# Two GNN layers: normalised graph convolution, then edge-conditioned message passing

A Trainium2 kernel in raw Bass, and a series of changes to it. Each change is traced through the code, then its result is given.

SP loads the edge indices, node features and weights; the vector engine and the tensor engine re-lay the indices, count the edges per node and test whether each superblock of T * P edges falls in a 64-node window. Each layer walks NSB superblocks in slots `k` of U = 4. SP loads indices, Pool gathers rows from a DRAM table, the vector engine builds one-hot windows, and PE multiplies them into a PSUM window that the vector engine adds into `acc`. Layer 1 also transposes edge features, adds the projected parts and applies Relu before the scatter. Explicit semaphores order dependent steps: `link` serialises dependent vector instructions through `s_v`, `s_pad`, `s_rawf` and `s_pass` order setup steps across engines, and `rows_free`, `idx_in`, `gathered` and `summed` recycle the slots.

## The inputs

The reference program's inputs, by name, type and shape:

~~~text
x: float32 [6250, 64]
src: int32 [200000]
dst: int32 [200000]
edge_attr_64: float32 [200000, 64]
L0_gnn_W: float32 [64, 64]
L0_gnn_b: float32 [64]
L1_gnn_msg_W1: float32 [192, 64]
L1_gnn_msg_b1: float32 [64]
L1_gnn_msg_W2: float32 [64, 64]
L1_gnn_msg_b2: float32 [64]
L1_gnn_upd_W1: float32 [128, 64]
L1_gnn_upd_b1: float32 [64]
L1_gnn_upd_W2: float32 [64, 64]
L1_gnn_upd_b2: float32 [64]
~~~

## The kernel

This version passes the check below.

~~~python
import concourse.bass as bass
from concourse import mybir
from concourse.alu_op_type import AluOpType as ALU
from contextlib import ExitStack
def gnn_two_layers(nc: bass.Bass, x, src, dst, edge_x, l0_w, l0_b, msg_w1, msg_b1, msg_w2, msg_b2,
                   upd_w1, upd_b1, upd_w2, upd_b2, out):
    f32, i32, bf16 = mybir.dt.float32, mybir.dt.int32, mybir.dt.bfloat16
    ACT = mybir.ActivationFunctionType
    AX = mybir.AxisListType.X
    N, D = x.shape
    E = src.shape[0]
    P = 128
    NB = 50
    NP = NB * P
    NFULL, NREST = N // P, N % P
    T = 8
    SB = T * P
    NSB = -(-E // SB)
    U = 4
    NIT = NSB // U
    assert NSB % U == 0 and NP >= N + 64
    CH = -(-E // (P * P))
    COLS = CH * P
    W = 64
    PASSES = -(-N // W)
    HI = 50
    LN_EPS = 1e-5
    src_dram = nc.dram_tensor("src_by_tile", (P, COLS), i32, kind="Internal").ap()
    g_dram = nc.dram_tensor("g_rows", (NP, D), f32, kind="Internal").ap()
    a_dram = nc.dram_tensor("a_rows", (NP, D), f32, kind="Internal").ap()
    b_dram = nc.dram_tensor("b_rows", (NP, D), f32, kind="Internal").ap()
    cnt_dram = nc.dram_tensor("count_by_node", (NB, P), f32, kind="Internal").ap()
    def wide(ap, axis, n):
        shape = list(ap.shape)
        shape[axis] = n
        return ap.broadcast_to(shape)
    ctx = ExitStack()
    with ctx:
        def sb(name, shape, dt=f32):
            return ctx.enter_context(nc.sbuf_tensor(name, shape, dt))
        def sem(name):
            return ctx.enter_context(nc.semaphore(name))
        ident = sb("ident", [P, P])
        first_row = sb("first_row", [P, P])
        ones = sb("ones", [P, P])
        iota_w = sb("iota_w", [P, W])
        iota_hist = sb("iota_hist", [P, P], bf16)
        eps_t = sb("eps_t", [P, 1])
        w_l0 = sb("w_l0", [D, D])
        b_l0 = sb("b_l0", [P, D])
        w_ab = sb("w_ab", [P, 2 * D])
        b_msg1 = sb("b_msg1", [P, D])
        w_msg2 = sb("w_msg2", [D + 1, D])
        w_upd1 = sb("w_upd1", [P, D])
        b_upd1 = sb("b_upd1", [D, 1])
        w_upd2 = sb("w_upd2", [D + 1, D])
        raw = sb("raw", [P, CH, P], i32)
        rawf = sb("rawf", [P, CH, P])
        srci = sb("srci", [P, COLS], i32)
        dstf = sb("dstf", [P, COLS])
        rel = sb("rel", [P, NSB, T])
        tmp_e = sb("tmp_e", [P, NSB, T])
        base_fast = sb("base_fast", [P, NSB])
        base = sb("base", [P, NSB])
        base_i = sb("base_i", [1, NSB], i32)
        base_pass = sb("base_pass", [P, NSB])
        bad = sb("bad", [P, 1])
        general = sb("general", [P, 1])
        fast = sb("fast", [P, 1])
        passes_i = sb("passes_i", [1, 1], i32)
        X = sb("X", [P, NB, D])
        H = sb("H", [P, NB + 1, D])
        Y = sb("Y", [P, NB, D])
        Z = sb("Z", [P, NB, D])
        hT = sb("hT", [P, NB * P])
        dlo, dhi = hT[:, 0:COLS], hT[:, COLS:2 * COLS]
        dsti = hT[:, 2 * COLS:3 * COLS].bitcast(i32)
        acc = sb("acc", [D + 1, NP])
        s1 = sb("s1", [P, NB])
        mean = sb("mean", [P, NB])
        s2 = sb("s2", [P, NB])
        std = sb("std", [P, NB])
        rstd = sb("rstd", [P, NB])
        cnt = sb("cnt", [P, NB])
        cntT = sb("cntT", [NB, P])
        dis = sb("dis", [P, NB])
        idx = sb("idx", [P, U, T], i32)
        rows = sb("rows", [P, U, T, D])
        eo = sb("eo", [P, U, T, 2 * D])
        wb = sb("wb", [P, U, D])
        eoT = sb("eoT", [P, 2, T, P])
        msg = sb("msg", [P, 2, T, D])
        one_lo = sb("one_lo", [P, 2, T, P], bf16)
        one_hi = sb("one_hi", [P, 2, T, HI], bf16)
        zeros = sb("zeros", [P, P], bf16)
        psum = ctx.enter_context(nc.psum_tensor("psum", [P, 8, 512], f32))
        wT = hT
        s_const = sem("s_const")
        s_pad = sem("s_pad")
        s_raw = [sem("s_raw_dst"), sem("s_raw_src")]
        s_x = sem("s_x")
        s_wt = sem("s_wt")
        s_tab = sem("s_tab")
        s_v = sem("s_v")
        s_rawf = sem("s_rawf")
        s_tabT = sem("s_tabT")
        s_srci = sem("s_srci")
        s_srcd = sem("s_srcd")
        s_dst_ready = sem("s_dst_ready")
        s_lohi = sem("s_lohi")
        s_basep = sem("s_basep")
        s_bad = sem("s_bad")
        s_badp = sem("s_badp")
        s_mode = sem("s_mode")
        s_oh = sem("s_oh")
        s_hfree = sem("s_hfree")
        s_hist = sem("s_hist")
        s_var = [sem("s_var0"), sem("s_var1")]
        s_std = [sem("s_std0"), sem("s_std1")]
        s_hready = [sem("s_hready0"), sem("s_hready1")]
        s_tr = sem("s_tr")
        s_trc = sem("s_trc")
        s_mm = sem("s_mm")
        s_mmc = sem("s_mmc")
        s_cntT = sem("s_cntT")
        s_cntTc = sem("s_cntTc")
        s_cntd = sem("s_cntd")
        s_cntr = sem("s_cntr")
        s_gd = sem("s_gd")
        s_abd = sem("s_abd")
        s_stT = sem("s_stT")
        s_stc = sem("s_stc")
        s_gelu_in = sem("s_gelu_in")
        s_gelu = sem("s_gelu")
        s_deg = sem("s_deg")
        s_dsq = sem("s_dsq")
        s_dis = sem("s_dis")
        s_acc0 = sem("s_acc0")
        s_wc = sem("s_wc")
        s_pass = [sem("s_pass0"), sem("s_pass1")]
        s_pdone = [sem("s_pdone0"), sem("s_pdone1")]
        s_u1 = sem("s_u1")
        s_u1c = sem("s_u1c")
        s_u2 = sem("s_u2")
        s_u2c = sem("s_u2c")
        s_u3 = sem("s_u3")
        s_u3c = sem("s_u3c")
        s_aclr = sem("s_aclr")
        s_one_row = sem("s_one_row")
        s_turn = [sem("s_turn_pool"), sem("s_turn_sp"), sem("s_turn_dve")]
        s_out = sem("s_out")
        idx_in = [[sem(f"idx_in{l}_{k}") for k in range(U)] for l in range(2)]
        gathered = [[sem(f"gathered{l}_{k}") for k in range(U)] for l in range(2)]
        rows_free = [sem(f"rows_free{l}") for l in range(2)]
        onehot = [sem(f"onehot{l}") for l in range(2)]
        summed = [sem(f"summed{l}") for l in range(2)]
        acc_add = [sem(f"acc_add{l}") for l in range(2)]
        e_in = [sem(f"e_in{k}") for k in range(U)]
        b_in = [sem(f"b_in{k}") for k in range(U)]
        transposed = sem("transposed")
        eoT_ready = sem("eoT_ready")
        pre_done = sem("pre_done")
        added = sem("added")
        relu_done = sem("relu_done")
        E_ROWS = E // P - (CH - 1) * P
        E_REST = E - (E // P) * P
        src_v, dst_v = (t[0:(CH - 1) * P * P].rearrange("(c q e) -> q c e", q=P, e=P) for t in (src, dst))
        TAIL = E // P * P
        def edge_row0(s):
            return s * SB
        block = ctx.enter_context(nc.Block())
        @block.sync
        def _(sp):
            sp.wait_ge(s_pad, 1)
            for n, (view, t) in enumerate(((dst_v, dst), (src_v, src))):
                if n:
                    sp.wait_ge(s_rawf, 1)
                sp.dma_start(raw[:, 0:CH - 1, :], view).then_inc(s_raw[n], 16)
                sp.dma_start(raw[0:E_ROWS, CH - 1, :],
                             t[(CH - 1) * P * P:TAIL].rearrange("(q e) -> q e", e=P)).then_inc(s_raw[n], 16)
                sp.dma_start(raw[E_ROWS:E_ROWS + 1, CH - 1, 0:E_REST],
                             t[TAIL:E].rearrange("(q e) -> q e", q=1)).then_inc(s_raw[n], 16)
                if n == 0:
                    sp.wait_ge(s_pad, 2)
                    sp.dma_start(X[:, 0:NFULL, :], x[0:NFULL * P, :].rearrange("(b p) d -> p b d", p=P)).then_inc(s_x, 16)
                    sp.dma_start(X[0:NREST, NFULL, :], x[NFULL * P:N, :]).then_inc(s_x, 16)
                    for w_to, w_from in (
                            (w_l0[:, :], l0_w), (w_msg2[0:D, :], msg_w2), (w_msg2[D:D + 1, :], msg_b2.rearrange("(a d) -> a d", a=1)),
                            (w_upd1[:, :], upd_w1), (w_upd2[0:D, :], upd_w2), (w_upd2[D:D + 1, :], upd_b2.rearrange("(a d) -> a d", a=1)),
                            (b_upd1[:, :], upd_b1.rearrange("(d a) -> d a", a=1)),
                            (w_ab[D:2 * D, 0:D], msg_w1[0:D, :]), (w_ab[D:2 * D, D:2 * D], msg_w1[D:2 * D, :]),
                            (b_l0[:, :], wide(l0_b.rearrange("(a d) -> a d", a=1), 0, P)),
                            (b_msg1[:, :], wide(msg_b1.rearrange("(a d) -> a d", a=1), 0, P))):
                        sp.dma_start(w_to, w_from).then_inc(s_wt, 16)
                    for k in range(U):
                        sp.dma_start(wb[0:D, k, :], msg_w1[2 * D:3 * D, :]).then_inc(s_wc, 16)
            sp.wait_ge(s_srci, 1)
            sp.dma_start(src_dram, srci[:, :]).then_inc(s_srcd, 16)
            sp.wait_ge(s_srcd, 16)
            sp.wait_ge(s_cntTc, 1)
            sp.dma_start(cnt_dram, cntT[:, :]).then_inc(s_cntd, 16)
            sp.wait_ge(s_cntd, 16)
            sp.wait_ge(s_acc0, 1)
            sp.dma_start(acc[D:D + 1, :], cnt_dram.rearrange("(a b) p -> a (b p)", a=1)).then_inc(s_cntr, 16)
            sp.wait_ge(s_mmc, NB // T + 1)
            sp.dma_start(g_dram.rearrange("(b p) d -> p b d", p=P), Y[:, :, :]).then_inc(s_gd, 16)
            sp.wait_ge(s_mode, 1)
            passes = sp.value_load(passes_i[0:1, 0:1], min_val=1, max_val=PASSES)
            with sp.Fori(0, passes) as r:
                with sp.Fori(0, NIT) as i:
                    for k in range(U):
                        sp.wait_ge(rows_free[0], r * NSB + i * U + k + 1)
                        sp.dma_start(idx[:, k, :], src_dram[:, bass.ds((i * U + k) * T, T)]).then_inc(idx_in[0][k], 16)
            sp.wait_ge(s_mmc, 2 * (NB // T + 1))
            sp.dma_start(a_dram.rearrange("(b p) d -> p b d", p=P), Y[:, :, :]).then_inc(s_abd, 16)
            sp.dma_start(b_dram.rearrange("(b p) d -> p b d", p=P), Z[:, :, :]).then_inc(s_abd, 16)
            sp.wait_ge(s_abd, 32)
            def load_superblock(r, s, k, tiles, rest):
                sp.wait_ge(summed[1], r * NSB + s + 1)
                if rest is None:
                    for half in range(2):
                        sp.dma_start(eo[:, k, half * 4:half * 4 + 4, 0:D],
                                     edge_x[bass.ds(s * SB + half * 4 * P, 4 * P), :].rearrange("(t p) d -> p t d", p=P)
                                     ).then_inc(e_in[k], 16)
                else:
                    sp.dma_start(eo[:, k, 0:tiles, 0:D],
                                 edge_x[s * SB:s * SB + tiles * P, :].rearrange("(t p) d -> p t d", p=P)).then_inc(e_in[k], 16)
                    sp.dma_start(eo[0:rest, k, tiles, 0:D], edge_x[s * SB + tiles * P:E, :]).then_inc(e_in[k], 16)
                b0 = sp.value_load(base_i[0:1, bass.ds(s, 1)], min_val=0, max_val=NP - W)
                sp.dma_start(wb[D:2 * D, k, :], b_dram[bass.ds(b0, W), :]).then_inc(b_in[k], 16)
                sp.wait_ge(rows_free[1], r * NSB + s + 1)
                sp.dma_start(idx[:, k, :], src_dram[:, bass.ds(s * T, T)]).then_inc(idx_in[1][k], 16)
            with sp.Fori(0, passes) as r:
                sp.wait_ge(s_pass[1], r + 1)
                sp.sem_inc(s_turn[1], 1)
                with sp.Fori(0, NIT - 1) as i:
                    for k in range(U):
                        load_superblock(r, i * U + k, k, T, None)
                for k in range(U):
                    s = (NIT - 1) * U + k
                    left = E - s * SB
                    if left >= SB:
                        load_superblock(r, s, k, T, None)
                    else:
                        load_superblock(r, s, k, left // P, left % P)
            sp.wait_ge(s_u3c, NB // T + 1)
            sp.dma_start(out[0:NFULL * P, :].rearrange("(b p) d -> p b d", p=P), Y[:, 0:NFULL, :]).then_inc(s_out, 16)
            sp.dma_start(out[NFULL * P:N, :], Y[0:NREST, NFULL, :]).then_inc(s_out, 16)
            sp.wait_ge(s_out, 32)
            sp.wait_ge(s_cntr, 16)
            sp.wait_ge(s_gd, 16)
        @block.gpsimd
        def _(pool):
            nc.gpsimd.memset(ones[:, :], 1.0).then_inc(s_const, 1)
            nc.gpsimd.iota(iota_w[:, :], [[1, W]], base=0, channel_multiplier=0,
                           allow_small_or_imprecise_dtypes=True).then_inc(s_const, 1)
            nc.gpsimd.iota(iota_hist[:, :], [[1, P]], base=0, channel_multiplier=0,
                           allow_small_or_imprecise_dtypes=True).then_inc(s_const, 1)
            nc.gpsimd.memset(zeros[:, :], 0.0).then_inc(s_const, 1)
            pool.wait_ge(s_const, 1)
            nc.gpsimd.affine_select(out=ident[:, :], in_=ones[:, :], compare_op=ALU.is_equal, fill=0.0, base=0,
                                    pattern=[[-1, P]], channel_multiplier=1).then_inc(s_const, 1)
            nc.gpsimd.affine_select(out=first_row[:, :], in_=ones[:, :], compare_op=ALU.is_equal, fill=0.0, base=0,
                                    pattern=[[0, P]], channel_multiplier=1).then_inc(s_const, 1)
            nc.gpsimd.memset(base_pass[:, :], 0.0).then_inc(s_const, 1)
            nc.gpsimd.memset(eps_t[:, :], LN_EPS).then_inc(s_const, 1)
            pool.wait_ge(s_mode, 1)
            passes = pool.value_load(passes_i[0:1, 0:1], min_val=1, max_val=PASSES)
            for layer, table in ((0, g_dram), (1, a_dram)):
                if layer == 0:
                    pool.wait_ge(s_gd, 16)
                else:
                    pool.wait_ge(s_abd, 32)
                with pool.Fori(0, passes) as r:
                    with pool.Fori(0, NIT) as i:
                        for k in range(U):
                            pool.wait_ge(idx_in[layer][k], 16 * (r * NIT + i + 1))
                            pool.sem_inc(s_turn[0], 1)
                            for t in range(T):
                                pool.indirect_dma_start(out=rows[:, k, t, :], out_offset=None, in_=table,
                                                        in_offset=bass.IndirectOffsetOnAxis(ap=idx[:, k, t:t + 1], axis=0)
                                                        ).then_inc(gathered[layer][k], 16)
        @block.vector
        def _(dve):
            chain = [0]
            def link(ins):
                chain[0] += 1
                ins.then_inc(s_v, 1)
                dve.wait_ge(s_v, chain[0])
            V = nc.vector
            V.memset(raw[:, CH - 1, :], -1000).then_inc(s_pad, 1)
            V.memset(X[:, :, :], 0.0).then_inc(s_pad, 1)
            link(V.memset(H[:, :, :], 0.0))
            link(V.memset(acc[:, :], 0.0))
            V.memset(eo[:, :, :, :], 0.0).then_inc(s_acc0, 1)
            dve.wait_ge(s_const, 8)
            dve.wait_ge(s_raw[0], 48)
            link(V.tensor_copy(rawf[:, :, :], raw[:, :, :]))
            V.memset(raw[:, CH - 1, :], 0).then_inc(s_rawf, 1)
            for c in range(0, CH, 4):
                m = min(4, CH - c)
                dve.wait_ge(s_tabT, c // 4 + 1)
                link(V.tensor_copy(dsti[:, c * P:(c + m) * P], psum[:, c // 4, 0:m * P]))
                link(V.tensor_copy(dstf[:, c * P:(c + m) * P], psum[:, c // 4, 0:m * P]))
            V.memset(s1[:, :], 0.0).then_inc(s_dst_ready, 1)
            link(V.tensor_scalar(dsti[:, :], dsti[:, :], 127, None, ALU.bitwise_and))
            link(V.tensor_copy(dlo[:, :], dsti[:, :]))
            link(V.tensor_tensor(dhi[:, :], dstf[:, :], dlo[:, :], ALU.subtract))
            link(V.tensor_scalar(dhi[:, :], dhi[:, :], 1.0 / P, None, ALU.mult))
            with dve.Fori(0, NSB // 2) as i:
                for k in range(2):
                    dve.wait_ge(s_hfree, 2 * i + k + 1)
                    for t in range(T):
                        col = (2 * i + k) * T + t
                        V.tensor_scalar(one_lo[:, k, t, :], iota_hist[:, :], dlo[:, bass.ds(col, 1)], None, ALU.is_equal)
                        last = V.tensor_scalar(one_hi[:, k, t, :], iota_hist[:, 0:HI], dhi[:, bass.ds(col, 1)], None, ALU.is_equal)
                    last.then_inc(s_oh, 1)
            dve.wait_ge(s_raw[1], 48)
            V.tensor_copy(rawf[:, :, :], raw[:, :, :]).then_inc(s_rawf, 1)
            for c in range(0, CH, 4):
                m = min(4, CH - c)
                dve.wait_ge(s_tabT, (CH + 3) // 4 + c // 4 + 1)
                ins = V.tensor_copy(srci[:, c * P:(c + m) * P], psum[:, c // 4, 0:m * P])
            ins.then_inc(s_srci, 1)
            dve.wait_ge(s_basep, 1)
            link(V.tensor_copy(base_fast[:, :], psum[:, 5, 0:NSB]))
            dst3 = dstf[:, 0:NSB * T].rearrange("p (s t) -> p s t", t=T)
            fast3 = wide(base_fast[:, :].rearrange("p (s t) -> p s t", t=1), 2, T)
            link(V.tensor_tensor(rel[:, :, :], dst3, fast3, ALU.subtract))
            link(V.tensor_scalar(tmp_e[:, :, :], rel[:, :, :], float(W), None, ALU.is_ge))
            link(V.tensor_reduce(bad[:, :], tmp_e[:, :, :], mybir.AxisListType.XY, ALU.add))
            link(V.tensor_scalar(tmp_e[:, :, :], rel[:, :, :], 0.0, None, ALU.is_lt))
            link(V.scalar_tensor_tensor(tmp_e[:, :, :], dst3, 0.0, tmp_e[:, :, :], ALU.is_ge, ALU.mult))
            link(V.tensor_reduce(general[:, :], tmp_e[:, :, :], mybir.AxisListType.XY, ALU.add))
            V.tensor_tensor(bad[:, :], bad[:, :], general[:, :], ALU.add).then_inc(s_bad, 1)
            dve.wait_ge(s_badp, 1)
            link(V.tensor_scalar(general[:, :], psum[:, 6, 0:1], 0.5, None, ALU.is_ge))
            link(V.tensor_scalar(fast[:, :], general[:, :], -1.0, 1.0, ALU.mult, ALU.add))
            V.tensor_scalar(passes_i[:, :], general[0:1, :], float(PASSES - 1), 1.0, ALU.mult, ALU.add).then_inc(s_mode, 1)
            dve.wait_ge(s_hist, 1)
            link(V.tensor_copy(cnt[:, :], psum[:, 4, 0:NB]))
            V.tensor_scalar(s2[:, :], cnt[:, :], 1.0, None, ALU.add).then_inc(s_deg, 1)
            dve.wait_ge(s_dsq, 1)
            V.reciprocal(dis[:, :], std[:, :]).then_inc(s_dis, 1)
            dve.wait_ge(s_dis, 1)
            dve.wait_ge(s_cntT, 1)
            V.tensor_copy(cntT[:, :], psum[0:NB, 5, 0:P]).then_inc(s_cntTc, 1)
            def bc(t):
                return wide(t[:, :].rearrange("p (b d) -> p b d", d=1), 2, D)
            def layer_norm_relu(n):
                link(V.tensor_reduce(s1[:, :], X[:, :, :], AX, ALU.add))
                link(V.tensor_scalar(mean[:, :], s1[:, :], 1.0 / D, None, ALU.mult))
                link(V.tensor_tensor(Y[:, :, :], X[:, :, :], bc(mean), ALU.subtract))
                link(V.tensor_tensor(Z[:, :, :], Y[:, :, :], Y[:, :, :], ALU.mult))
                V.tensor_reduce(s2[:, :], Z[:, :, :], AX, ALU.add).then_inc(s_var[n], 1)
                dve.wait_ge(s_std[n], 1)
                link(V.reciprocal(rstd[:, :], std[:, :]))
                V.scalar_tensor_tensor(H[:, 1:NB + 1, :], Y[:, :, :], 0.0, bc(rstd), ALU.max, ALU.mult).then_inc(s_hready[n], 1)
            def edge_pass_setup(r, layer):
                link_r(V.tensor_scalar(tmp_e[:, :, 0], base_pass[:, :], general[:, :], None, ALU.mult))
                link_r(V.scalar_tensor_tensor(base[:, :], base_fast[:, :], fast[:, :], tmp_e[:, :, 0], ALU.mult, ALU.add))
                link_r(V.tensor_copy(base_i[:, :], base[0:1, :]))
                link_r(V.tensor_scalar(base_pass[:, :], base_pass[:, :], float(W), None, ALU.add))
                base3 = wide(base[:, :].rearrange("p (s t) -> p s t", t=1), 2, T)
                V.tensor_tensor(rel[:, :, :], dst3, base3, ALU.subtract).then_inc(s_pass[layer], 1)
                dve.wait_ge(s_pass[layer], r + 1)
                dve.sem_inc(s_turn[2], 1)
            s_setup = [None]
            def link_r(ins):
                n, r, s, per = s_setup[0]
                s_setup[0] = (n + 1, r, s, per)
                ins.then_inc(s, 1)
                dve.wait_ge(s, r * per + n + 1)
            def window_onehots(s, out_slot):
                for t in range(T):
                    ins = V.tensor_scalar(out_slot[:, t, D:2 * D], iota_w[:, :], rel2[:, bass.ds(s * T + t, 1)], None, ALU.is_equal)
                return ins
            rel2 = rel[:, :, :].rearrange("p s t -> p (s t)")
            dve.wait_ge(s_x, 32)
            layer_norm_relu(0)
            for c in range(0, NB, 4):
                m = min(4, NB - c)
                dve.wait_ge(s_tr, c // 4 + 1)
                V.tensor_copy(hT[0:D, c * P:(c + m) * P], psum[0:D, (c // 4) % 2, 0:m * P]).then_inc(s_trc, 1)
            for c in range(0, NB, T):
                m = min(T, NB - c)
                dve.wait_ge(s_mm, c // T + 1)
                g3 = wide(dis[:, c:c + m].rearrange("p (b d) -> p b d", d=1), 2, D)
                V.tensor_tensor(Y[:, c:c + m, :], psum[:, 2 + (c // T) % 2, 0:m * D].rearrange("p (b d) -> p b d", d=D), g3,
                                ALU.mult).then_inc(s_mmc, 1)
            passes = dve.value_load(passes_i[0:1, 0:1], min_val=1, max_val=PASSES)
            for layer in range(2):
                if layer == 1:
                    link(V.memset(base_pass[:, :], 0.0))
                    link(V.memset(acc[0:D, :], 0.0))
                with dve.Fori(0, passes) as r:
                    s_setup[0] = (0, r, s_pdone[layer], 4)
                    edge_pass_setup(r, layer)
                    with dve.Fori(0, NIT) as i:
                        for k in range(U):
                            n = r * NSB + i * U + k
                            s = i * U + k
                            dve.wait_ge(summed[layer], n + 1)
                            window_onehots(s, eo[:, k]).then_inc(onehot[layer], 1)
                            if layer == 1:
                                dve.wait_ge(gathered[1][k], 16 * T * (r * NIT + i + 1))
                                dve.wait_ge(pre_done, n + 1)
                                V.tensor_tensor(msg[:, k % 2, :, :], psum[:, 4 + k % 2, :].rearrange("p (t d) -> p t d", d=D),
                                                rows[:, k, :, :], ALU.add).then_inc(added, 1)
                            b0 = dve.value_load(base_i[0:1, bass.ds(s, 1)], min_val=0, max_val=NP - W)
                            dve.wait_ge(summed[layer], n + U + 1)
                            V.tensor_tensor(acc[0:D, bass.ds(b0, W)], acc[0:D, bass.ds(b0, W)], psum[0:D, 6 + k % 2, 0:W],
                                            ALU.add).then_inc(acc_add[layer], 1)
                            dve.wait_ge(acc_add[layer], n + 3)
                if layer == 0:
                    V.memset(s1[:, :], 0.0).then_inc(s_stc, 1)
                    for c in range(0, NB, T):
                        m = min(T, NB - c)
                        dve.wait_ge(s_stT, c // T + 1)
                        V.tensor_tensor(Z[:, c:c + m, :], psum[:, (c // T) % 2, 0:m * D].rearrange("p (b d) -> p b d", d=D),
                                        Y[:, c:c + m, :], ALU.add).then_inc(s_stc, 1)
                    link(V.tensor_tensor(X[:, :, :], X[:, :, :], H[:, 1:NB + 1, :], ALU.add))
                    dve.wait_ge(s_stc, (NB + T - 1) // T + 1)
                    link(V.tensor_tensor(Z[:, :, :], Z[:, :, :], bc(dis), ALU.mult))
                    dve.wait_ge(s_wt, 11 * 16)
                    b3 = wide(b_l0[:, :].rearrange("p (b d) -> p b d", b=1), 1, NB)
                    V.tensor_tensor(Z[:, :, :], Z[:, :, :], b3, ALU.add).then_inc(s_gelu_in, 1)
                    dve.wait_ge(s_gelu, 1)
                    link(V.tensor_tensor(X[:, :, :], X[:, :, :], Z[:, :, :], ALU.add))
                    layer_norm_relu(1)
                    for c in range(0, NB, 4):
                        m = min(4, NB - c)
                        dve.wait_ge(s_tr, (NB + 3) // 4 + c // 4 + 1)
                        V.tensor_copy(hT[D:2 * D, c * P:(c + m) * P], psum[D:2 * D, (c // 4) % 2, 0:m * P]).then_inc(s_trc, 1)
                    for c in range(0, NB, T):
                        m = min(T, NB - c)
                        dve.wait_ge(s_mm, (NB + T - 1) // T + c // T + 1)
                        j = 2 + 2 * ((c // T) % 2)
                        ps3 = psum[:, j:j + 2, :].rearrange("p a (b d) -> p (a b) d", d=2 * D)[:, 0:m, :]
                        V.tensor_copy(Y[:, c:c + m, :], ps3[:, :, 0:D])
                        b1 = wide(b_msg1[:, :].rearrange("p (b d) -> p b d", b=1), 1, m)
                        V.tensor_tensor(Z[:, c:c + m, :], ps3[:, :, D:2 * D], b1, ALU.add).then_inc(s_mmc, 1)
            V.memset(s1[:, :], 0.0).then_inc(s_aclr, 1)
            for c in range(0, NP, 512):
                m = min(512, NP - c)
                q = c // 512
                dve.wait_ge(s_u1, q + 1)
                V.tensor_copy(hT[0:D, c:c + m], psum[0:D, q % 2, 0:m]).then_inc(s_u1c, 1)
            dve.wait_ge(s_u1, NP // 512 + 1)
            V.memset(acc[D:D + 1, :], 1.0).then_inc(s_one_row, 1)
            for c in range(0, NB, T):
                m = min(T, NB - c)
                dve.wait_ge(s_u3, c // T + 1)
                V.tensor_tensor(Y[:, c:c + m, :], psum[:, 4 + (c // T) % 2, 0:m * D].rearrange("p (b d) -> p b d", d=D),
                                X[:, c:c + m, :], ALU.add).then_inc(s_u3c, 1)
        @block.scalar
        def _(act):
            act.wait_ge(s_const, 8)
            def sqrt_var(n):
                act.wait_ge(s_var[n], 1)
                nc.scalar.activation(std[:, :], s2[:, :], ACT.Sqrt, bias=eps_t[:, :], scale=1.0 / D).then_inc(s_std[n], 1)
            act.wait_ge(s_deg, 1)
            nc.scalar.activation(std[:, :], s2[:, :], ACT.Sqrt).then_inc(s_dsq, 1)
            sqrt_var(0)
            act.wait_ge(s_gelu_in, 1)
            nc.scalar.activation(Z[:, :, :], Z[:, :, :], ACT.Gelu).then_inc(s_gelu, 1)
            sqrt_var(1)
            passes = act.value_load(passes_i[0:1, 0:1], min_val=1, max_val=PASSES)
            with act.Fori(0, passes) as r:
                with act.Fori(0, NIT) as i:
                    for k in range(U):
                        n = r * NSB + i * U + k
                        act.wait_ge(transposed, n + 1)
                        nc.scalar.activation(eoT[:, k % 2, 0:4, :], psum[:, 2 * (k % 2), :].rearrange("p (t e) -> p t e", e=P), ACT.Copy)
                        nc.scalar.activation(eoT[:, k % 2, 4:8, :], psum[:, 2 * (k % 2) + 1, :].rearrange("p (t e) -> p t e", e=P),
                                             ACT.Copy).then_inc(eoT_ready, 1)
                        act.wait_ge(added, n + 1)
                        nc.scalar.activation(msg[:, k % 2, :, :], msg[:, k % 2, :, :], ACT.Relu).then_inc(relu_done, 1)
            act.wait_ge(s_wt, 11 * 16)
            for c in range(0, NP, 512):
                m = min(512, NP - c)
                q = c // 512
                act.wait_ge(s_u2, q + 1)
                nc.scalar.activation(acc[0:D, c:c + m], psum[0:D, 2 + q % 2, 0:m], ACT.Relu, bias=b_upd1[:, :]).then_inc(s_u2c, 1)
        @block.tensor
        def _(pe):
            TT = nc.tensor
            pe.wait_ge(s_const, 8)
            def index_transposes(n):
                pe.wait_ge(s_rawf, n + 1)
                for c in range(CH):
                    ins = TT.transpose(psum[:, c // 4, (c % 4) * P:(c % 4 + 1) * P], rawf[:, c, :], ident[:, :])
                    if c % 4 == 3 or c == CH - 1:
                        ins.then_inc(s_tabT, 1)
            index_transposes(0)
            pe.wait_ge(s_dst_ready, 1)
            TT.matmul(psum[:, 5, 0:NSB], first_row[:, :], dstf[:, 0:NSB * T:T], start=True, stop=True).then_inc(s_basep, 1)
            TT.matmul(psum[:, 4, 0:HI], zeros[:, :], zeros[:, 0:HI], start=True, stop=False)
            pe.sem_inc(s_hfree, 2)
            with pe.Fori(0, NSB // 2) as i:
                for k in range(2):
                    pe.wait_ge(s_oh, 2 * i + k + 1)
                    for t in range(T):
                        ins = TT.matmul(psum[:, 4, 0:HI], one_lo[:, k, t, :], one_hi[:, k, t, :], start=False, stop=False)
                    ins.then_inc(s_hfree, 1)
            TT.matmul(psum[:, 4, 0:HI], zeros[:, :], zeros[:, 0:HI], start=False, stop=True).then_inc(s_hist, 1)
            index_transposes(1)
            pe.wait_ge(s_bad, 1)
            TT.matmul(psum[:, 6, 0:1], ones[:, :], bad[:, :], start=True, stop=True).then_inc(s_badp, 1)
            pe.wait_ge(s_dis, 1)
            TT.transpose(psum[0:NB, 5, 0:P], cnt[:, :], ident[:, :]).then_inc(s_cntT, 1)
            pe.wait_ge(s_hready[0], 1)
            pe.wait_ge(s_srci, 1)
            for b in range(NB):
                c = b // 4
                if b % 4 == 0 and c >= 2:
                    pe.wait_ge(s_trc, c - 1)
                ins = TT.transpose(psum[0:D, c % 2, (b % 4) * P:(b % 4 + 1) * P], H[:, b + 1, :], ident[:, :])
                if b % 4 == 3 or b == NB - 1:
                    ins.then_inc(s_tr, 1)
            pe.wait_ge(s_wt, 11 * 16)
            pe.wait_ge(s_trc, (NB + 3) // 4)
            for b in range(NB):
                c = b // T
                if b % T == 0 and c >= 2:
                    pe.wait_ge(s_mmc, c - 1)
                ins = TT.matmul(psum[:, 2 + c % 2, (b % T) * D:(b % T + 1) * D], hT[0:D, b * P:(b + 1) * P], w_l0[:, :],
                                start=True, stop=True)
                if b % T == T - 1 or b == NB - 1:
                    ins.then_inc(s_mm, 1)
            passes = pe.value_load(passes_i[0:1, 0:1], min_val=1, max_val=PASSES)
            pe.wait_ge(s_mmc, (NB + T - 1) // T)
            pe.wait_ge(s_acc0, 1)
            pe.sem_inc(summed[0], U)
            pe.sem_inc(rows_free[0], U)
            pe.sem_inc(acc_add[0], 2)
            with pe.Fori(0, passes) as r:
                with pe.Fori(0, NIT) as i:
                    for k in range(U):
                        n = r * NSB + i * U + k
                        pe.wait_ge(onehot[0], n + 1)
                        pe.wait_ge(gathered[0][k], 16 * T * (r * NIT + i + 1))
                        pe.wait_ge(acc_add[0], n + 1)
                        for t in range(T):
                            ins = TT.matmul(psum[0:D, 6 + k % 2, 0:W], rows[:, k, t, :], eo[:, k, t, D:2 * D],
                                            start=(t == 0), stop=(t == T - 1))
                        ins.then_inc(summed[0], 1)
                        pe.wait_ge(summed[0], n + U + 1)
                        pe.sem_inc(rows_free[0], 1)
            pe.wait_ge(s_stc, 1)
            for b in range(NB):
                c = b // T
                if b % T == 0 and c >= 2:
                    pe.wait_ge(s_stc, c)
                ins = TT.transpose(psum[:, c % 2, (b % T) * D:(b % T + 1) * D], acc[0:D, b * P:(b + 1) * P], ident[0:D, 0:D])
                if b % T == T - 1 or b == NB - 1:
                    ins.then_inc(s_stT, 1)
            pe.wait_ge(s_hready[1], 1)
            for b in range(NB):
                c = b // 4
                if b % 4 == 0 and c >= 2:
                    pe.wait_ge(s_trc, (NB + 3) // 4 + c - 1)
                ins = TT.transpose(psum[:, c % 2, (b % 4) * P:(b % 4 + 1) * P],
                                   H[:, b:b + 2, :].rearrange("p b d -> p (b d)"), ident[:, :])
                if b % 4 == 3 or b == NB - 1:
                    ins.then_inc(s_tr, 1)
            pe.wait_ge(s_trc, 2 * ((NB + 3) // 4))
            for b in range(NB):
                c = b // T
                if b % T == 0 and c >= 2:
                    pe.wait_ge(s_mmc, (NB + T - 1) // T + c - 1)
                j = 2 + 2 * (c % 2) + (b % T) // 4
                ins = TT.matmul(psum[:, j, (b % 4) * 2 * D:(b % 4 + 1) * 2 * D], hT[D:2 * D, b * P:(b + 1) * P], w_ab[D:2 * D, :],
                                start=True, stop=True)
                if b % T == T - 1 or b == NB - 1:
                    ins.then_inc(s_mm, 1)
            pe.wait_ge(s_mmc, 2 * ((NB + T - 1) // T))
            pe.wait_ge(s_wc, 16 * U)
            pe.sem_inc(summed[1], U)
            pe.sem_inc(rows_free[1], U)
            pe.sem_inc(acc_add[1], 2)
            with pe.Fori(0, passes) as r:
                with pe.Fori(0, NIT) as i:
                    for k in range(U):
                        n = r * NSB + i * U + k
                        v = r * NIT + i + 1
                        pe.wait_ge(onehot[1], n + 1)
                        pe.wait_ge(e_in[k], 32 * v)
                        for t in range(T):
                            ins = TT.transpose(psum[:, 2 * (k % 2) + t // 4, (t % 4) * P:(t % 4 + 1) * P], eo[:, k, t, :], ident[:, :])
                        ins.then_inc(transposed, 1)
                        pe.wait_ge(eoT_ready, n + 1)
                        pe.wait_ge(b_in[k], 16 * v)
                        for t in range(T):
                            ins = TT.matmul(psum[:, 4 + k % 2, t * D:(t + 1) * D], eoT[:, k % 2, t, :], wb[:, k, :],
                                            start=True, stop=True)
                        ins.then_inc(pre_done, 1)
                        pe.wait_ge(relu_done, n + 1)
                        pe.sem_inc(rows_free[1], 1)
                        pe.wait_ge(acc_add[1], n + 1)
                        for t in range(T):
                            ins = TT.matmul(psum[0:D, 6 + k % 2, 0:W], msg[:, k % 2, t, :], eo[:, k, t, D:2 * D],
                                            start=(t == 0), stop=(t == T - 1))
                        ins.then_inc(summed[1], 1)
            pe.wait_ge(s_aclr, 1)
            pe.wait_ge(s_cntr, 16)
            for c in range(0, NP, 512):
                m = min(512, NP - c)
                q = c // 512
                if q >= 2:
                    pe.wait_ge(s_u1c, q - 1)
                TT.matmul(psum[0:D, q % 2, 0:m], w_msg2[:, :], acc[:, c:c + m], start=True, stop=True).then_inc(s_u1, 1)
            for c in range(0, NP, 512):
                m = min(512, NP - c)
                q = c // 512
                pe.wait_ge(s_u1c, q + 1)
                if q >= 2:
                    pe.wait_ge(s_u2c, q - 1)
                TT.matmul(psum[0:D, 2 + q % 2, 0:m], w_upd1[:, :], hT[:, c:c + m], start=True, stop=True).then_inc(s_u2, 1)
            pe.wait_ge(s_u2c, NP // 512 + 1)
            pe.wait_ge(s_one_row, 1)
            for b in range(NB):
                c = b // T
                if b % T == 0 and c >= 2:
                    pe.wait_ge(s_u3c, c - 1)
                ins = TT.matmul(psum[:, 4 + c % 2, (b % T) * D:(b % T + 1) * D], acc[:, b * P:(b + 1) * P], w_upd2[:, :],
                                start=True, stop=True)
                if b % T == T - 1 or b == NB - 1:
                    ins.then_inc(s_u3, 1)
_INS = ['x', 'src', 'dst', 'edge_attr_64', 'L0_gnn_W', 'L0_gnn_b', 'L1_gnn_msg_W1', 'L1_gnn_msg_b1', 'L1_gnn_msg_W2',
        'L1_gnn_msg_b2', 'L1_gnn_upd_W1', 'L1_gnn_upd_b1', 'L1_gnn_upd_W2', 'L1_gnn_upd_b2']
def kernel(**inputs):
    import numpy as _np
    import concourse.bacc as _bacc
    from concourse import mybir as _mybir
    from concourse.bass_utils import run_bass_kernel_spmd as _run
    nc = _bacc.Bacc("TRN2", target_bir_lowering=False, num_devices=1)
    arrays, args = {}, []
    for name in _INS:
        a = _np.ascontiguousarray(inputs[name])
        arrays[f"in_{name}_dram"] = a
        args.append(nc.dram_tensor(f"in_{name}_dram", a.shape, _mybir.dt.from_np(a.dtype), kind="ExternalInput").ap())
    args.append(nc.dram_tensor("out_0_dram", inputs['x'].shape, _mybir.dt.float32, kind="ExternalOutput").ap())
    gnn_two_layers(nc, *args)
    r = _run(nc, [arrays], core_ids=[0])
    return r.results[0]["out_0_dram"]
~~~

## The check

Each version is built for the chip and then run in the instruction-level simulator with its race detector on. The run must end, and the outputs must be finite and agree with the reference within bounds. A version can fail by a data race (a PSUM bank conflict among them), a semaphore race, a deadlock, NaN or inf, wrong values, a read of memory that it has not written, or a refusal by the build. The simulator fills memory that was never written with NaN and refuses most reads of bytes that still belong to an earlier tile.

## Change 1, to the kernel above

~~~diff
--- before.py
+++ after.py
@@ -147,7 +147,6 @@
         s_u3c = sem("s_u3c")
         s_aclr = sem("s_aclr")
         s_one_row = sem("s_one_row")
-        s_turn = [sem("s_turn_pool"), sem("s_turn_sp"), sem("s_turn_dve")]
         s_out = sem("s_out")
         idx_in = [[sem(f"idx_in{l}_{k}") for k in range(U)] for l in range(2)]
         gathered = [[sem(f"gathered{l}_{k}") for k in range(U)] for l in range(2)]
@@ -181,7 +180,6 @@
                 sp.dma_start(raw[E_ROWS:E_ROWS + 1, CH - 1, 0:E_REST],
                              t[TAIL:E].rearrange("(q e) -> q e", q=1)).then_inc(s_raw[n], 16)
                 if n == 0:
-                    sp.wait_ge(s_pad, 2)
                     sp.dma_start(X[:, 0:NFULL, :], x[0:NFULL * P, :].rearrange("(b p) d -> p b d", p=P)).then_inc(s_x, 16)
                     sp.dma_start(X[0:NREST, NFULL, :], x[NFULL * P:N, :]).then_inc(s_x, 16)
                     for w_to, w_from in (
@@ -232,7 +230,6 @@
                 sp.dma_start(idx[:, k, :], src_dram[:, bass.ds(s * T, T)]).then_inc(idx_in[1][k], 16)
             with sp.Fori(0, passes) as r:
                 sp.wait_ge(s_pass[1], r + 1)
-                sp.sem_inc(s_turn[1], 1)
                 with sp.Fori(0, NIT - 1) as i:
                     for k in range(U):
                         load_superblock(r, i * U + k, k, T, None)
@@ -275,7 +272,6 @@
                     with pool.Fori(0, NIT) as i:
                         for k in range(U):
                             pool.wait_ge(idx_in[layer][k], 16 * (r * NIT + i + 1))
-                            pool.sem_inc(s_turn[0], 1)
                             for t in range(T):
                                 pool.indirect_dma_start(out=rows[:, k, t, :], out_offset=None, in_=table,
                                                         in_offset=bass.IndirectOffsetOnAxis(ap=idx[:, k, t:t + 1], axis=0)
@@ -289,14 +285,15 @@
                 dve.wait_ge(s_v, chain[0])
             V = nc.vector
             V.memset(raw[:, CH - 1, :], -1000).then_inc(s_pad, 1)
-            V.memset(X[:, :, :], 0.0).then_inc(s_pad, 1)
+            link(V.memset(X[:, :, :], 0.0))
             link(V.memset(H[:, :, :], 0.0))
             link(V.memset(acc[:, :], 0.0))
             V.memset(eo[:, :, :, :], 0.0).then_inc(s_acc0, 1)
             dve.wait_ge(s_const, 8)
             dve.wait_ge(s_raw[0], 48)
             link(V.tensor_copy(rawf[:, :, :], raw[:, :, :]))
-            V.memset(raw[:, CH - 1, :], 0).then_inc(s_rawf, 1)
+            link(V.memset(raw[:, CH - 1, :], 0))
+            V.memset(bad[:, :], 0.0).then_inc(s_rawf, 1)
             for c in range(0, CH, 4):
                 m = min(4, CH - c)
                 dve.wait_ge(s_tabT, c // 4 + 1)
@@ -364,7 +361,6 @@
                 base3 = wide(base[:, :].rearrange("p (s t) -> p s t", t=1), 2, T)
                 V.tensor_tensor(rel[:, :, :], dst3, base3, ALU.subtract).then_inc(s_pass[layer], 1)
                 dve.wait_ge(s_pass[layer], r + 1)
-                dve.sem_inc(s_turn[2], 1)
             s_setup = [None]
             def link_r(ins):
                 n, r, s, per = s_setup[0]
~~~

The change drops the `s_turn` semaphores, removes SP's `s_pad` wait of 2 while linking the `X` memset through `s_v`, and moves the first `s_rawf` increment to a new `bad` memset. Two things are to be checked: whether the loads into `X` start only after its memset has finished, and whether `s_rawf` at 1 implies that `rawf` is written and the `raw` tail cleared.

The vector engine issues `V.memset(raw[:, CH - 1, :], -1000).then_inc(s_pad, 1)` and then `link(V.memset(X[:, :, :], 0.0))`. The second memset raises `s_v` to 1, and the wait inside `link` is `dve.wait_ge(s_v, chain[0])`, which holds the vector engine's own program. SP's program runs `sp.wait_ge(s_pad, 1)`, three loads into `raw`, and then the load into `X[:, 0:NFULL, :]`. So the `raw` memset completes, `s_pad` becomes 1, and SP can issue four DMAs in a row while `X` is still being zeroed. Memset and load write the same bytes with no order between them, and a zero that lands after a loaded value wipes it.

For `s_rawf`, the links bring `s_v` to 4 with the copy into `rawf` and to 5 with the clearing of the `raw` tail, and the vector engine waits for both before it issues the `bad` memset. `s_rawf` at 1 therefore does imply both writes. The dropped `s_turn` lines were a declaration and three `sem_inc` calls. The two unordered writes of `X` remain as a data race.

Verdict: it fails with a data race.

Result: the version failed with a data race.

~~~text
RaceCondition: Single-core race (core 0)
WRITE(X) without proper synchronization with prior op WRITE(X) which is DVE instruction #2, but this WRITE is only synchronized with DVE instructions through #1. The current op is SDMA packets on HWDGE queue of SP (qSPDynamicHW) engines 0,1,2,3,4,5,6,7,8,9,10,11,12,13,14,15 (#3 on engine 0).
Prior Instruction I-720 : DVE Memset out=[dt.float32@X_set:[[3200, 128], [1, 3200]]] mode=Const constant=0  update:S[s_v]++1
Current Instruction I-56 :  SP DMACopy out=[dt.float32@X_set:[[3200, 128], [64, 48], [1, 64]]] in=[dt.float32@in_x_dram_set:[[256, 32], [8192, 48], [1, 256]]] queue=qSPDynamicHW mode=Copy oob_is_err=True cce_op=AluOpType.bypass single_packet=False dst_dge_shape=(262144, 4, 256, 48, 1048576, 32, 0, 1) ant_dge_precooked=False  update:S[s_x]+=16
~~~

## Change 2, to the kernel above

This one passes the check and is taken as given; a later change starts from it.

~~~diff
--- before.py
+++ after.py
@@ -232,7 +232,6 @@
                 sp.dma_start(idx[:, k, :], src_dram[:, bass.ds(s * T, T)]).then_inc(idx_in[1][k], 16)
             with sp.Fori(0, passes) as r:
                 sp.wait_ge(s_pass[1], r + 1)
-                sp.sem_inc(s_turn[1], 1)
                 with sp.Fori(0, NIT - 1) as i:
                     for k in range(U):
                         load_superblock(r, i * U + k, k, T, None)
@@ -275,7 +274,6 @@
                     with pool.Fori(0, NIT) as i:
                         for k in range(U):
                             pool.wait_ge(idx_in[layer][k], 16 * (r * NIT + i + 1))
-                            pool.sem_inc(s_turn[0], 1)
                             for t in range(T):
                                 pool.indirect_dma_start(out=rows[:, k, t, :], out_offset=None, in_=table,
                                                         in_offset=bass.IndirectOffsetOnAxis(ap=idx[:, k, t:t + 1], axis=0)
~~~

## Change 3, to the kernel above

~~~diff
--- before.py
+++ after.py
@@ -296,7 +296,8 @@
             dve.wait_ge(s_const, 8)
             dve.wait_ge(s_raw[0], 48)
             link(V.tensor_copy(rawf[:, :, :], raw[:, :, :]))
-            V.memset(raw[:, CH - 1, :], 0).then_inc(s_rawf, 1)
+            link(V.memset(raw[:, CH - 1, :], 0))
+            V.memset(bad[:, :], 0.0).then_inc(s_rawf, 1)
             for c in range(0, CH, 4):
                 m = min(4, CH - c)
                 dve.wait_ge(s_tabT, c // 4 + 1)
@@ -364,7 +365,6 @@
                 base3 = wide(base[:, :].rearrange("p (s t) -> p s t", t=1), 2, T)
                 V.tensor_tensor(rel[:, :, :], dst3, base3, ALU.subtract).then_inc(s_pass[layer], 1)
                 dve.wait_ge(s_pass[layer], r + 1)
-                dve.sem_inc(s_turn[2], 1)
             s_setup = [None]
             def link_r(ins):
                 n, r, s, per = s_setup[0]
~~~

The change links the clearing of the `raw` tail through `s_v`, moves the first `s_rawf` increment to a new memset of `bad`, and removes the vector engine's `s_turn[2]` increment. Two things are to be checked: whether `s_rawf` at 1 still implies that `rawf` is written and the `raw` tail cleared, and whether `s_pass[layer]` alone orders `rel` and `base_i` before their readers.

After the `H` and `acc` memsets `s_v` stands at 2. The copy into `rawf` raises it to 3 and the linked clearing of `raw[:, CH - 1, :]` raises it to 4; the vector engine waits for each value before going on. Only then does it issue the `bad` memset that raises `s_rawf`. At 1, `rawf` is written and the tail is cleared, as SP's `src` loads and PE's first transposes need. The later reduction into `bad` sits behind `s_tabT`, which PE raises after waiting for `s_rawf`.

In `edge_pass_setup` four `link_r` calls raise `s_pdone[layer]` by 4 per pass and wait for `r * per + n + 1`; the third copies `base_i`. The subtraction into `rel` is issued after all four and raises `s_pass[layer]` once. The vector engine waits for r + 1 before its one-hots and its `value_load` of `base_i`, and SP, in layer 1, before its own `value_load` of `base_i`. The next pass overwrites `base_i` after SP's reads, which precede `b_in`, `pre_done` and the vector engine's add. `s_turn[2]` stood in one `sem_inc` and in no `wait_ge`, so both places hold.

Verdict: it passes the check.

Result: the version passed the check.

## Change 4, on top of change 3

~~~diff
--- before.py
+++ after.py
@@ -181,7 +181,6 @@
                 sp.dma_start(raw[E_ROWS:E_ROWS + 1, CH - 1, 0:E_REST],
                              t[TAIL:E].rearrange("(q e) -> q e", q=1)).then_inc(s_raw[n], 16)
                 if n == 0:
-                    sp.wait_ge(s_pad, 2)
                     sp.dma_start(X[:, 0:NFULL, :], x[0:NFULL * P, :].rearrange("(b p) d -> p b d", p=P)).then_inc(s_x, 16)
                     sp.dma_start(X[0:NREST, NFULL, :], x[NFULL * P:N, :]).then_inc(s_x, 16)
                     for w_to, w_from in (
@@ -289,7 +288,7 @@
                 dve.wait_ge(s_v, chain[0])
             V = nc.vector
             V.memset(raw[:, CH - 1, :], -1000).then_inc(s_pad, 1)
-            V.memset(X[:, :, :], 0.0).then_inc(s_pad, 1)
+            link(V.memset(X[:, :, :], 0.0))
             link(V.memset(H[:, :, :], 0.0))
             link(V.memset(acc[:, :], 0.0))
             V.memset(eo[:, :, :, :], 0.0).then_inc(s_acc0, 1)
@@ -365,6 +364,7 @@
                 base3 = wide(base[:, :].rearrange("p (s t) -> p s t", t=1), 2, T)
                 V.tensor_tensor(rel[:, :, :], dst3, base3, ALU.subtract).then_inc(s_pass[layer], 1)
                 dve.wait_ge(s_pass[layer], r + 1)
+                dve.sem_inc(s_turn[2], 1)
             s_setup = [None]
             def link_r(ins):
                 n, r, s, per = s_setup[0]
~~~

The change removes SP's wait for `s_pad` to reach 2, makes the `X` memset signal `s_v` through `link` instead of `s_pad`, and restores the `s_turn[2]` increment. Two things are to be checked: whether each `s_v` wait made by `link` matches the increments issued before it, and whether the memset of `X` is finished before the loads of `x` write that buffer.

`link` adds 1 to `chain[0]`, attaches an increment of 1 to `s_v` and waits for `chain[0]`. The sequence is now the memset of `X`, then `H`, then `acc`, the copy into `rawf`, and the clearing of the `raw` tail, with values 1, 2, 3, 4, 5. Each increment is issued before the wait for the same number, and every later link moves up by one on both sides. The `s_v` counts match, and the restored `s_turn[2]` increment has no `wait_ge` on it.

`s_pad` now receives a single increment, from `V.memset(raw[:, CH - 1, :], -1000).then_inc(s_pad, 1)`. `sp.wait_ge(s_pad, 1)` is met when that memset completes. SP then issues three `raw` loads and the load into `X[:, 0:NFULL, :]`. On the other side the vector engine may only have begun `link(V.memset(X[:, :, :], 0.0))`, and its wait for `s_v` at 1 delays the `H` memset, not SP. Zeroing and loading write the same bytes of `X` unordered. This is a data race, and zeros can replace features that `layer_norm_relu(0)` reads.

Verdict: it fails with a data race.

Result: the version failed with a data race.

~~~text
RaceCondition: Single-core race (core 0)
WRITE(X) without proper synchronization with prior op WRITE(X) which is DVE instruction #2, but this WRITE is only synchronized with DVE instructions through #1. The current op is SDMA packets on HWDGE queue of SP (qSPDynamicHW) engines 0,1,2,3,4,5,6,7,8,9,10,11,12,13,14,15 (#3 on engine 0).
Prior Instruction I-729 : DVE Memset out=[dt.float32@X_set:[[3200, 128], [1, 3200]]] mode=Const constant=0  update:S[s_v]++1
Current Instruction I-56 :  SP DMACopy out=[dt.float32@X_set:[[3200, 128], [64, 48], [1, 64]]] in=[dt.float32@in_x_dram_set:[[256, 32], [8192, 48], [1, 256]]] queue=qSPDynamicHW mode=Copy oob_is_err=True cce_op=AluOpType.bypass single_packet=False dst_dge_shape=(262144, 4, 256, 48, 1048576, 32, 0, 1) ant_dge_precooked=False  update:S[s_x]+=16
~~~

## Change 5, on top of change 2

~~~diff
--- before.py
+++ after.py
@@ -181,7 +181,6 @@
                 sp.dma_start(raw[E_ROWS:E_ROWS + 1, CH - 1, 0:E_REST],
                              t[TAIL:E].rearrange("(q e) -> q e", q=1)).then_inc(s_raw[n], 16)
                 if n == 0:
-                    sp.wait_ge(s_pad, 2)
                     sp.dma_start(X[:, 0:NFULL, :], x[0:NFULL * P, :].rearrange("(b p) d -> p b d", p=P)).then_inc(s_x, 16)
                     sp.dma_start(X[0:NREST, NFULL, :], x[NFULL * P:N, :]).then_inc(s_x, 16)
                     for w_to, w_from in (
@@ -274,6 +273,7 @@
                     with pool.Fori(0, NIT) as i:
                         for k in range(U):
                             pool.wait_ge(idx_in[layer][k], 16 * (r * NIT + i + 1))
+                            pool.sem_inc(s_turn[0], 1)
                             for t in range(T):
                                 pool.indirect_dma_start(out=rows[:, k, t, :], out_offset=None, in_=table,
                                                         in_offset=bass.IndirectOffsetOnAxis(ap=idx[:, k, t:t + 1], axis=0)
@@ -362,7 +362,6 @@
                 base3 = wide(base[:, :].rearrange("p (s t) -> p s t", t=1), 2, T)
                 V.tensor_tensor(rel[:, :, :], dst3, base3, ALU.subtract).then_inc(s_pass[layer], 1)
                 dve.wait_ge(s_pass[layer], r + 1)
-                dve.sem_inc(s_turn[2], 1)
             s_setup = [None]
             def link_r(ins):
                 n, r, s, per = s_setup[0]
~~~

The change removes SP's wait for `s_pad` to reach 2, restores the Pool engine's `s_turn[0]` increment, and removes the vector engine's `s_turn[2]` increment. Two things are to be checked: whether the loads of `x` into `X` are ordered after the memset of `X`, and whether `s_pass[layer]` alone orders the writes of `rel` and `base_i` before their readers in each pass.

`s_pad` receives two increments: the memset of the `raw` tail makes it 1 and `V.memset(X[:, :, :], 0.0).then_inc(s_pad, 1)` makes it 2. SP's one remaining wait on it is `sp.wait_ge(s_pad, 1)`, met by the first memset. SP then issues three `raw` loads and the load into `X[:, 0:NFULL, :]`. The `X` memset covers 50 * 64 = 3200 elements per partition; at one element per cycle of 0.96 GHz (the Trainium skill, "VectorE: DVE Perf Modes") that is about 3.3 µs. The DMA and the memset write the same bytes, and the value 2 that marks the memset's end holds back no load. `dve.wait_ge(s_x, 32)` orders the later reads of `X`, not these two writes.

In each pass four `link_r` calls finish `base_i` before the subtraction into `rel` is issued, and that subtraction raises `s_pass[layer]`. The vector engine and, in layer 1, SP wait for r + 1 before reading. `s_turn[0]` and `s_turn[2]` have no `wait_ge`. That place holds, but the writes of `X` are a data race.

Verdict: it fails with a data race.

Result: the version failed with a data race.

~~~text
RaceCondition: Single-core race (core 0)
WRITE(X) without proper synchronization with prior op WRITE(X) which is DVE instruction #2, but this WRITE is only synchronized with DVE instructions through #1. The current op is SDMA packets on HWDGE queue of SP (qSPDynamicHW) engines 0,1,2,3,4,5,6,7,8,9,10,11,12,13,14,15 (#3 on engine 0).
Prior Instruction I-728 : DVE Memset out=[dt.float32@X_set:[[3200, 128], [1, 3200]]] mode=Const constant=0  update:S[s_pad]++1
Current Instruction I-56 :  SP DMACopy out=[dt.float32@X_set:[[3200, 128], [64, 48], [1, 64]]] in=[dt.float32@in_x_dram_set:[[256, 32], [8192, 48], [1, 256]]] queue=qSPDynamicHW mode=Copy oob_is_err=True cce_op=AluOpType.bypass single_packet=False dst_dge_shape=(262144, 4, 256, 48, 1048576, 32, 0, 1) ant_dge_precooked=False  update:S[s_x]+=16
~~~
